# A change to a kernel

A Trainium2 kernel in Tile. Each change is traced through the code before it is run; then its result is given, and at the end why.

## The inputs

From the reference program:

~~~python
kernel_name = 'mk_conv_preact_d2_conv_nchw256_c8e142'
def setup_inputs(seed: int = 0):
    np.random.seed(seed)
    _w = jnp.asarray
    def _rec_inputs():
        import jax
        import jax.numpy as jnp
        _gk = jax.random.key(seed)
        x = -0.0003482 + 1 * jax.random.normal(jax.random.fold_in(_gk, 1), (8, 256, 96, 96), jnp.float32)
        return x
    x = _rec_inputs()
    def _L0_conv_setup():
        import jax, jax.numpy as jnp
        import numpy as np
        NUM_HEADS = 8
        EPS = 1e-12
        def pconv(x, w, b=None):
            y = jnp.einsum('bchw,oc->bohw', x, w)
            if b is not None:
                y = y + b[None, :, None, None]
            return y
        def l2_normalize_lastdim(z):
            n = jnp.sqrt(jnp.sum(jnp.real(z * jnp.conj(z)), axis=-1, keepdims=True))
            return z / jnp.maximum(n, EPS)
        key = jax.random.key(seed)
        ks = jax.random.split(key, 9)
        b, c, h, w = (8, 256, 96, 96)
        scale = 0.02
        x = jax.random.normal(ks[0], (b, c, h, w), dtype=jnp.float32)
        w1 = jax.random.normal(ks[1], (c, c), dtype=jnp.float32) * scale
        b1 = jax.random.normal(ks[2], (c,), dtype=jnp.float32) * scale
        w2 = jax.random.normal(ks[3], (c, c), dtype=jnp.float32) * scale
        b2 = jax.random.normal(ks[4], (c,), dtype=jnp.float32) * scale
        w3 = jax.random.normal(ks[5], (c, c), dtype=jnp.float32) * scale
        b3 = jax.random.normal(ks[6], (c,), dtype=jnp.float32) * scale
        w_out = jax.random.normal(ks[7], (c, c), dtype=jnp.float32) * scale
        temperature = jnp.ones((NUM_HEADS, 1, 1), dtype=jnp.float32)
        return {'x': x, 'w1': w1, 'b1': b1, 'w2': w2, 'b2': b2, 'w3': w3, 'b3': b3, 'w_out': w_out, 'temperature': temperature}
    _L0_conv_all = _L0_conv_setup()
    _L0_conv_in = {k: v for k, v in _L0_conv_all.items() if k in ('w1', 'b1', 'w2', 'b2', 'w3', 'b3', 'w_out', 'temperature', )}
    del _L0_conv_all
    def _L1_conv_setup():
        import jax, jax.numpy as jnp
        import numpy as np
        EPS = 1e-06
        key = jax.random.key(seed)
        ks = jax.random.split(key, 7)
        B, C, H, W = (8, 256, 128, 128)
        ratio = 8
        d = C // ratio
        x = jax.random.normal(ks[0], (B, C, H, W), dtype=jnp.float32)
        Wq = jax.random.normal(ks[1], (d, C), dtype=jnp.float32) * 0.05
        bq = jax.random.normal(ks[2], (d,), dtype=jnp.float32) * 0.05
        Wk = jax.random.normal(ks[3], (d, C), dtype=jnp.float32) * 0.05
        bk = jax.random.normal(ks[4], (d,), dtype=jnp.float32) * 0.05
        Wv = jax.random.normal(ks[5], (C, C), dtype=jnp.float32) * 0.05
        bv = jax.random.normal(ks[6], (C,), dtype=jnp.float32) * 0.05
        return {'x': x, 'Wq': Wq, 'bq': bq, 'Wk': Wk, 'bk': bk, 'Wv': Wv, 'bv': bv}
    _L1_conv_all = _L1_conv_setup()
    _L1_conv_in = {k: v for k, v in _L1_conv_all.items() if k in ('Wq', 'bq', 'Wk', 'bk', 'Wv', 'bv', )}
    del _L1_conv_all
    return {
        "x": x,
        "L0_conv_w1": _L0_conv_in["w1"],
        "L0_conv_b1": _L0_conv_in["b1"],
        "L0_conv_w2": _L0_conv_in["w2"],
        "L0_conv_b2": _L0_conv_in["b2"],
        "L0_conv_w3": _L0_conv_in["w3"],
        "L0_conv_b3": _L0_conv_in["b3"],
        "L0_conv_w_out": _L0_conv_in["w_out"],
        "L0_conv_temperature": _L0_conv_in["temperature"],
        "L1_conv_Wq": _L1_conv_in["Wq"],
        "L1_conv_bq": _L1_conv_in["bq"],
        "L1_conv_Wk": _L1_conv_in["Wk"],
        "L1_conv_bk": _L1_conv_in["bk"],
        "L1_conv_Wv": _L1_conv_in["Wv"],
        "L1_conv_bv": _L1_conv_in["bv"],
    }
~~~

## The kernel

This version passes the check below. Parts that the changes do not touch are left out, as marked.

~~~python
from contextlib import ExitStack
from math import pi, sin
import concourse.bass as bass
import concourse.tile as tile
from concourse import mybir
from concourse.masks import make_identity
from concourse._compat import with_exitstack
F32 = mybir.dt.float32
AF = mybir.ActivationFunctionType
ALU = mybir.AluOpType
AX = mybir.AxisListType
P = 128
KC = 2
HEAD = 32
D = 32
ROWS = 8
TR = 4
NZ = 33
NH = 8
GN_EPS = 1e-5
NORM_EPS = 1e-12
KSUM_EPS = 1e-6
@with_exitstack
def two_layer_kernel(ctx: ExitStack, tc: tile.TileContext, x, w1t, b1, w2t, b2, w3, b3, wot, temp,
                     wqt, bq, wkt, bk, wvt, bv, gavg, gmat, tmat, out):
    nc = tc.nc
    B, C, H, W = x.shape
    HW = H * W
    NT = H // ROWS
    TW = ROWS * W
    CH = 384
    PR = CH // W
    NC = HW // CH
    NB = 4
    NS = NC // NB
    assert C == KC * P and H == W and TW == 2 * CH and NT == 2 * NS and NC == 2 * NT and W <= P and PR == TR
    const = ctx.enter_context(tc.tile_pool(name="const", bufs=1))
    one = ctx.enter_context(tc.tile_pool(name="one", bufs=1))
    two = ctx.enter_context(tc.tile_pool(name="two", bufs=2))
    ring = ctx.enter_context(tc.tile_pool(name="ring", bufs=4))
    psum = ctx.enter_context(tc.tile_pool(name="psum", bufs=5, space=bass.MemoryType.PSUM))
    dram = ctx.enter_context(tc.tile_pool(name="dram", bufs=1, space=bass.MemoryType.DRAM))
    pacc = ctx.enter_context(tc.tile_pool(name="pacc", bufs=3, space=bass.MemoryType.PSUM))
    x_v = x.rearrange("b (k p) h w -> b p k (h w)", p=P)
    out_v = out.rearrange("b (k p) h w -> b p k (h w)", p=P)
    arenas = [const.tile([P, KC, HW], F32, name=f"arena{i}") for i in range(2)]
    def x_of(b):
        return arenas[b % 2]
    def y_of(b):
        return arenas[1 - b % 2]
    def x_col(h):
        if h < H // 2:
            t, r = divmod(h, PR)
        elif h == H // 2:
            t, r = 0, 2 * PR - 1
        else:
            t = (H - h) // PR
            r = 2 * PR - 1 - (H - h) % PR
        return ((NT - 1 - t) * ROWS + r) * W
    def chunk_rows(c):
        t, half = NT - 1 - c // 2, c % 2
        if not half:
            return [(PR * t, PR)]
        return [(H - PR * t - PR + 1, PR)] if t else [(H - PR + 1, PR - 1), (H // 2, 1)]
    def acc_tile(name):
        return pacc.tile([P, 512], F32, tag="acc", name=name)
    def ring_tile(name):
        return ring.tile([P, 6 * C], F32, tag="ring", name=name)
    def ps_tile(name):
        return psum.tile([P, 512], F32, tag="ps", name=name)
    def load_x(b, t):
        for c in (2 * (NT - 1 - t), 2 * (NT - 1 - t) + 1):
            for h, n in chunk_rows(c):
                nc.sync.dma_start(out=x_of(b)[:, :, x_col(h):x_col(h) + n * W], in_=x_v[b, :, :, h * W:(h + n) * W])
# ... lines 75 to 79 left out
    ident = const.tile([P, P], F32, name="ident")
    make_identity(nc, ident)
    ones = const.tile([P, P], F32, name="ones")
    nc.vector.memset(ones, 1.0)
    mask4 = const.tile([P, D + 4], F32, name="mask4")
    nc.vector.memset(mask4, 0.0)
    gsel = const.tile([P, NZ, 4], F32, name="gsel")
    nc.vector.memset(gsel, 0.0)
    esel = const.tile([P, 4], F32, name="esel")
# ... lines 89 to 94 left out
    rep4 = const.tile([P, P], F32, name="rep4")
# ... lines 96 to 98 left out
    sel8 = const.tile([P, 8 * D], F32, name="sel8")
    nc.vector.tensor_copy(sel8.rearrange("p (i d) -> p i d", d=D), rep4[:, 0:8].unsqueeze(2).to_broadcast([P, 8, D]))
    NX = 6
    xT = const.tile([P, NX, 2, C + 2], F32, name="xT")
    nc.vector.memset(xT, 1.0)
    turn = [0, 0]
    def xt_slot(sums=False):
        turn[sums] += 1
        return xT[:, NX - 2 + turn[1] % 2 if sums else turn[0] % (NX - 2)]
    at = const.tile([P, KC, NZ + 3, NH], F32, name="at")
    nc.vector.memset(at, 0.0)
    gavg_sb = const.tile([P, P], F32, name="gavg_sb")
# ... lines 111 to 118 left out
    half = const.tile([P, 1], F32, name="half")
    nc.vector.memset(half, 1.0)
    nc.vector.memset(half[0:W], 0.5 ** 0.5)
    epsb = const.tile([P, 1], F32, name="epsb")
    nc.vector.memset(epsb, GN_EPS)
    wo = const.tile([P, KC, C], F32, name="wo")
    wo_v = wot.rearrange("(n q) o -> q n o", q=HEAD)
    wv = const.tile([P, KC, C], F32, name="wv")
    nc.scalar.dma_start(out=wv, in_=wvt.rearrange("(k p) o -> p k o", p=P))
    wkq0 = const.tile([P, KC, 2, D], F32, name="wkq0")
    for c, v in enumerate((wkt, wqt)):
        nc.scalar.dma_start(out=wkq0[:, :, c, :], in_=v.rearrange("(k p) o -> p k o", p=P))
    b12col = const.tile([P, 4], F32, name="b12col")
    b3col = const.tile([P, KC], F32, name="b3col")
    bkq4 = const.tile([P, 2], F32, name="bkq4")
    tcol = const.tile([P, KC], F32, name="tcol")
# ... lines 135 to 149 left out
    csn = const.tile([P, 3, H], F32, name="csn")
    N = H // 2
# ... lines 152 to 157 left out
    rt = dram.tile([H, 2 * W], F32, name="rt")
# ... lines 159 to 172 left out
    def window(h):
        v = rt[h:h + TR, 1:1 + W]
        return bass.AP(v.tensor, v.offset, [[1, W], [2 * W, TR], [1, W]])
    def stats_chunk(st, b, c):
        for k in range(KC):
            nc.vector.bn_stats(out=st[:, k, c, :], in_=x_of(b)[:, k, c * CH:(c + 1) * CH])
    def new_stats(name):
        return two.tile([P, KC, NC, 6], F32, tag="st", name=name)
    def group_norm(st, name):
        mv = two.tile([P, KC, 2], F32, tag="mv", name=f"mv_{name}")
# ... lines 183 to 189 left out
        dm = two.tile([P, KC], F32, tag="dm", name=f"dm_{name}")
        nc.vector.tensor_sub(dm, mv[:, :, 0], pm[:, 0:KC])
        dv = two.tile([P, KC], F32, tag="dv", name=f"dv_{name}")
        nc.scalar.activation(dv, dm, AF.Square)
        nmean = two.tile([P, KC], F32, tag="nmean", name=f"nmean_{name}")
# ... lines 195 to 197 left out
        sd = two.tile([P, KC], F32, tag="sd", name=f"sd_{name}")
        nc.scalar.activation(sd, pv[:, 0:KC], AF.Sqrt, bias=epsb)
        rstd = two.tile([P, KC], F32, tag="rstd", name=f"rstd_{name}")
        nc.vector.reciprocal(rstd, sd)
        return nmean, rstd, mv, dm
    def image(t):
        return t.rearrange("p k (h w) -> p k h w", w=W)
    def even_odd(b, u):
        nr = PR if u < NT else 1
        t = ring_tile(f"eo_{b}_{u}").rearrange("p (c k n) -> p c k n", c=2, k=KC)
        x_t = image(x_of(b))
        rows = [PR * u + i for i in range(nr)]
        if u in (0, NT):
            parts = [(0, 1)] + ([(1, nr)] if nr > 1 else [])
        else:
            parts = [(0, nr)]
        for lo, hi in parts:
            n = hi - lo
            ra = x_col(rows[lo]) // W
            rp = x_col((H - rows[lo]) % H) // W
            back = slice(rp, rp - n if rp >= n else None, -1)
            for c in range(2):
                eng = nc.vector if u in (0, 1, NT) or b == 0 and u % 2 else nc.gpsimd
                op = (eng.tensor_add, eng.tensor_sub)[c]
                pop = (nc.gpsimd.tensor_add, nc.gpsimd.tensor_sub)[c]
                d = t[:, c, :, 0:nr * W].rearrange("p k (h w) -> p k h w", w=W)
                op(d[:, :, lo:hi, 1:W], x_t[:, :, ra:ra + n, 1:W], x_t[:, :, back, W - 1:0:-1])
                pop(d[:, :, lo:hi, 0:1], x_t[:, :, ra:ra + n, 0:1], x_t[:, :, back, 0:1])
        return t, nr * W
    s0 = {}
    def pair_sums(b):
        st0 = new_stats(f"st0_{b}")
        acc = [acc_tile(f"acc{c}_{b}") for c in range(2)]
        def products(t, np_, first, last):
            for c in range(2):
                for m in range(KC):
                    mm = nc.tensor.matmul(acc[c][:, m * C:m * C + (KC - m) * P], lhsT=t[0:np_, c, m * P:(m + 1) * P],
                                          rhs=t[0:np_, c, m * P:C], start=(first and m == 0), stop=(last and c == 1),
                                          skip_group_check=True)
                    if first and m:
                        tc.keep_in_program_order(mm)
        pending, first = None, True
        us = [*range(NT - 1, -1, -1), NT]
        ahead = even_odd(b, us[0])
        for u in us:
            eo, cols = ahead
            for i in range(0, cols, P):
                if i == 0 and u < NT:
                    ahead = even_odd(b, u - 1 if u else NT)
                np_ = min(P, cols - i)
                pt = ps_tile(f"eoT_{b}_{u}_{i}")
                for c in range(2):
                    for k in range(KC):
                        nc.tensor.transpose(pt[0:np_, c * C + k * P:c * C + (k + 1) * P], eo[:, c, k, i:i + np_], ident)
                t = xt_slot(True)
                weight = half[0:np_] if u in (0, NT) and i == 0 else 1.0
                nc.scalar.activation(t[0:np_, :, 0:C], pt[0:np_, :].rearrange("p (c n) -> p c n", c=2), AF.Copy,
                                     scale=weight)
                if pending is not None:
                    products(*pending, first, False)
                    first = False
                pending = (t, np_)
                if b and u < NT and i:
                    stats_chunk(st0, b, 2 * (NT - 1 - u) + i // P - 1)
                yield
        if not b:
            for c in range(NC):
                stats_chunk(st0, b, c)
        s0[b] = st0, acc, products, pending
    y0 = {}
    m0 = {}
    def attention(b):
        st0, acc, products, pending = s0.pop(b)
# ... lines 271 to 273 left out
        nc.sync.dma_start(out=wl[:, :, 2 * C:3 * C], in_=w3.rearrange("(k p) i -> p k i", p=P))
        w12, w3n = wl[:, :, 0:2 * C], wl[:, :, 2 * C:3 * C]
        nmean, rstd, mv, dm = yield from group_norm(st0, f"a{b}")
        pm = ps_tile(f"mu_{b}")
        for k in range(KC):
            nc.tensor.matmul(pm[0:1, k * P:(k + 1) * P], lhsT=mv[:, k, 0:1], rhs=ident, start=True, stop=True)
        scr = [ring_tile(f"scr{i}_{b}") for i in range(3)]
        mu = scr[0][0:1, 4 * C:6 * C].rearrange("p (c n) -> p c n", c=2)
        nc.vector.tensor_copy(mu[:, 0, :], pm[0:1, 0:C])
        nc.vector.tensor_scalar_mul(mu[:, 1, :], mu[:, 0, :], -2.0 * HW)
        nc.vector.tensor_mul(dm, dm, rstd)
        yield 2
        pb = ps_tile(f"qkm_{b}")
        for k in range(KC):
            nc.tensor.matmul(pb[0:1, :], lhsT=dm[:, k:k + 1], rhs=w12[:, k, :], start=(k == 0), stop=False,
                             skip_group_check=True)
        for k in range(4):
            nc.tensor.matmul(pb[0:1, k * P:(k + 1) * P], lhsT=b12col[:, k:k + 1], rhs=ident, start=False, stop=(k == 3),
                             skip_group_check=True)
        yield 1
        qkm = scr[1][0:1, :].rearrange("p (c n) -> p c n", c=3)
        nc.scalar.copy(qkm[:, 0, :], pb[0:1, :])
        nc.vector.tensor_scalar_mul(qkm[:, 1, :], qkm[:, 0, :], 2.0 * HW)
        nc.vector.tensor_mul(qkm[:, 2, :], qkm[:, 0, :], qkm[:, 1, :])
        for m in range(KC):
            nc.tensor.matmul(acc[0][:, m * C:m * C + (KC - m) * P], lhsT=mu[:, 1, m * P:(m + 1) * P],
                             rhs=mu[:, 0, m * P:C], start=False, stop=False, skip_group_check=True)
        products(*pending, False, True)
        yield 1
        CW = 3 * P
        odd = scr[2][:, 4 * C:4 * C + CW]
        nc.scalar.copy(odd, acc[1][:, 0:CW])
        cov = scr[2][:, 0:4 * C].rearrange("p (c n) -> p c n", c=2)
        nc.vector.tensor_add(cov[:, 0, 0:CW], acc[0][:, 0:CW], odd)
        nc.vector.tensor_sub(cov[:, 1, 0:CW], acc[0][:, 0:CW], odd)
        yield 2
        pt = ps_tile(f"covT_{b}")
        for c in range(2):
            nc.tensor.transpose(pt[:, c * P:(c + 1) * P], cov[:, c, P:2 * P], ident)
# ... lines 313 to 315 left out
        def block(c, k, m):
            i = (0, 1, 3, 2)[2 * k + m] * P
            return cov[:, c, i:i + P]
        yield 2
        prod = scr[0][:, 0:4 * C].rearrange("p (k n) -> p k n", k=KC)
        for m in range(KC):
            pv = ps_tile(f"cw_{b}_{m}")
            for k in range(KC):
                nc.tensor.matmul(pv, lhsT=block(0, k, m), rhs=w12[:, k, :], start=(k == 0), stop=(k == KC - 1))
            nc.vector.scalar_tensor_tensor(prod[:, m, :], in0=pv, scalar=rstd[:, m:m + 1], in1=w12[:, m, :],
                                           op0=ALU.mult, op1=ALU.mult)
            yield 1
        pu = ps_tile(f"cw2_{b}")
        for m in range(KC):
            for k in range(KC):
                nc.tensor.matmul(pu[:, m * C:(m + 1) * C], lhsT=block(1, k, m), rhs=w12[:, k, C:2 * C],
                                 start=(k == 0), stop=(k == KC - 1))
        cw2 = scr[2][:, 4 * C:6 * C].rearrange("p (k n) -> p k n", k=KC)
        for m in range(KC):
            nc.scalar.activation(cw2[:, m, :], pu[:, m * C:(m + 1) * C], AF.Copy, scale=rstd[:, m:m + 1])
        yield 2
        pl = ps_tile(f"lg_{b}")
        lg = [pl[:, m * P:(m + 1) * P] for m in range(KC)]
        for m in range(KC):
            r = slice(m * P, (m + 1) * P)
            for k in range(KC):
                nc.tensor.matmul(lg[m], lhsT=w12[:, k, r], rhs=cw2[:, k, r], start=(k == 0), stop=False)
            nc.tensor.matmul(lg[m], lhsT=qkm[:, 1, r], rhs=qkm[:, 0, C + m * P:C + (m + 1) * P],
                             start=False, stop=True)
            yield 1
        pk = ps_tile(f"ssk_{b}")
        for k in range(KC):
            nc.tensor.matmul(pk[:, 0:C], lhsT=ones, rhs=prod[:, k, C:2 * C], start=(k == 0), stop=False)
        nc.tensor.matmul(pk[:, 0:C], lhsT=ones[0:1, :], rhs=qkm[:, 2, C:2 * C], start=False, stop=True)
        rk = scr[0][:, 4 * C:5 * C]
        nc.scalar.activation(rk, pk[:, 0:C], AF.Sqrt, scale=0.5 * HW)
        nc.vector.tensor_scalar_max(rk, rk, NORM_EPS)
        nc.vector.reciprocal(rk, rk)
        yield 1
        pq = ps_tile(f"ssq_{b}")
        for m in range(KC):
            r = slice(m * P, (m + 1) * P)
            for k in range(KC):
                nc.tensor.matmul(pq[:, m:m + 1], lhsT=prod[:, k, r], rhs=ones[:, 0:1], start=(k == 0), stop=False)
            nc.tensor.matmul(pq[:, m:m + 1], lhsT=qkm[:, 2, r], rhs=ones[0:1, 0:1], start=False, stop=True)
        rq = one.tile([P, KC], F32, tag="rq", name=f"rq_{b}")
        nc.scalar.activation(rq, pq[:, 0:KC], AF.Sqrt, scale=0.5 * HW)
        nc.vector.tensor_scalar_max(rq, rq, NORM_EPS)
        nc.vector.reciprocal(rq, rq)
        nc.vector.scalar_tensor_tensor(rq, in0=rq, scalar=0.5 * HW, in1=tcol, op0=ALU.mult, op1=ALU.mult)
        yield 3
        for m in range(KC):
            l = two.tile([P, HEAD], F32, tag="l", name=f"l_{b}_{m}")
            for j in range(4):
                s = slice(32 * j, 32 * j + 32)
                nc.vector.tensor_mul(l[s, :], lg[m][s, s], rk[s, m * P + 32 * j:m * P + 32 * j + 32])
            nc.vector.tensor_scalar_mul(l, l, rq[:, m:m + 1])
            nmax = two.tile([P, 1], F32, tag="nmax", name=f"nmax_{b}_{m}")
            nc.vector.reduce_max(nmax, l, axis=AX.X, negate=True)
            ssum = two.tile([P, 1], F32, tag="ssum", name=f"ssum_{b}_{m}")
            nc.scalar.activation(l, l, AF.Exp, bias=nmax, accum_out=ssum)
            nc.vector.reciprocal(ssum, ssum)
            sbd = scr[0][:, 5 * C + m * P:5 * C + (m + 1) * P]
            nc.gpsimd.memset(sbd, 0.0)
            for j in range(4):
                s = slice(32 * j, 32 * j + 32)
                nc.vector.tensor_scalar_mul(sbd[s, s], l[s, :], ssum[s, :])
            yield (5, 2)[m]
            pa = ps_tile(f"at_{b}_{m}")
            nc.tensor.matmul(pa[:, 0:4 * NZ], lhsT=sbd, rhs=gsel.rearrange("p n h -> p (n h)"), start=True, stop=True)
            nc.vector.tensor_copy(at[:, m, 0:NZ, 4 * m:4 * m + 4], pa[:, 0:4 * NZ].rearrange("p (n h) -> p n h", h=4))
            nc.vector.tensor_add(at[:, m, 16, 4 * m:4 * m + 4], esel, pa[:, 64:68])
        yield 1
        MZ = (NZ + 3) * NH
        mz = one.tile([P, KC, MZ], F32, tag="wbig", name=f"mz_{b}")
        for k in range(KC):
            pm = ps_tile(f"mz_{b}_{k}")
            for m in range(KC):
                nc.tensor.matmul(pm[:, 0:MZ], lhsT=w3n[:, m, k * P:(k + 1) * P],
                                 rhs=at[:, m].rearrange("p n h -> p (n h)"), start=(m == 0), stop=(m == KC - 1))
            nc.vector.tensor_scalar_mul(mz[:, k, :], pm[:, 0:MZ], rstd[:, k:k + 1])
            yield 1
        m0[b] = mz, nmean
    def columns(t, k, c, j):
        return t[:, k, c * P:(c + 1) * P] if c < 2 else t[:, k, 2 * P:2 * P + 32]
    def blocks(c):
        return [slice(0, P)] if c < 2 else [slice(32 * j, 32 * j + 32) for j in range(4)]
    def rotate(b):
        y = image(y_of(b))
        ys = one.tile([P, KC, H + 1], F32, tag="ys", name=f"ys_{b}")
        def turned(h, xt, tm):
            pu = ps_tile(f"y_{b}_{h}")
            for r in range(2):
                for k in range(KC):
                    o = (r * KC + k) * (W + 1)
                    nc.tensor.matmul(pu[:, o:o + W + 1], lhsT=xt[0:W, r, k * P:(k + 1) * P], rhs=tm[:, h % TR + r, :],
                                     start=True, stop=True)
            src = pu[:, 0:2 * KC * (W + 1)].rearrange("p (r k w) -> p k w r", r=2, k=KC)
            nc.vector.tensor_copy(y[:, :, :, h:h + 2], src[:, :, W - 1::-1, :])
            nc.vector.tensor_copy(ys[:, :, h:h + 2], src[:, :, W, :])
        def load_r(h):
            tm = two.tile([W, TR, W + 1], F32, tag="tm", name=f"tm_{b}_{h}")
            (nc.scalar if b else nc.sync).dma_start(out=tm[:, :, 0:W], in_=window(h))
            nc.gpsimd.tensor_copy(tm[:, :, W:W + 1], csn[0:W, 2, h:h + TR].unsqueeze(2))
            return tm
        pending = None
        last = (0, H // 2, H - TR)
        groups = [*(g for g in range(0, H, TR) if g not in last), *last]
        tm = load_r(groups[0])
        for h in [g + i for g in groups for i in range(0, TR, 2)]:
            pt = ps_tile(f"xr_{b}_{h}")
            for r in range(2):
                o = x_col(h + r)
                for k in range(KC):
                    nc.tensor.transpose(pt[0:W, r * C + k * P:r * C + (k + 1) * P], x_of(b)[:, k, o:o + W], ident)
            xt = xt_slot()
            nc.scalar.copy(xt[0:W, :, 0:C], pt[0:W, :].rearrange("p (r n) -> p r n", r=2))
            if pending is not None:
                turned(*pending)
            if h % TR == 0 and h != groups[-1]:
                ahead = load_r(groups[groups.index(h) + 1])
            pending = (h, xt, tm)
            if h % TR:
                tm = ahead
            yield
        turned(*pending)
        y0[b] = ys
    st1s = {}
    def images(b):
        mz, nmean = m0.pop(b)
        ys = y0.pop(b)
        x, y = x_of(b), y_of(b)
        nc.vector.tensor_copy(ys[:, :, H:H + 1], nmean.unsqueeze(2))
        pg = ps_tile(f"zs_{b}")
        for c in range(3):
            for j, r in enumerate(blocks(c)):
                for k in range(KC):
                    mm = nc.tensor.matmul(pg[r, c * (H + 1):(c + 1) * (H + 1)], lhsT=columns(mz, k, c, j), rhs=ys[:, k, :],
                                          start=(c == 0 and k == 0), stop=False, skip_group_check=True)
                    if c or k:
                        tc.keep_in_program_order(mm)
        atf = at.rearrange("p m n h -> p m (n h)")
        for c in range(3):
            for j, r in enumerate(blocks(c)):
                for k in range(KC):
                    nc.tensor.matmul(pg[r, c * (H + 1) + H:(c + 1) * (H + 1)], lhsT=columns(atf, k, c, j),
                                     rhs=b3col[:, k:k + 1], start=False, stop=(k == KC - 1), skip_group_check=True)
        beta = one.tile([P, 3], F32, tag="beta", name=f"beta_{b}")
        nc.vector.tensor_copy(beta.unsqueeze(2), pg[:, 0:3 * (H + 1)].rearrange("p (c h) -> p c h", c=3)[:, :, H:H + 1])
        sg = one.tile([P, 3, H], F32, tag="sg", name=f"sg_{b}")
        for c in range(3):
            nc.vector.scalar_tensor_tensor(sg[:, c, :], in0=csn[:, 1, :], scalar=beta[:, c:c + 1],
                                           in1=pg[:, c * (H + 1):c * (H + 1) + H], op0=ALU.mult, op1=ALU.add)
        tab = one.tile([P, 5, H], F32, tag="tab", name=f"tab_{b}")
        for i, (c, o, op) in enumerate(((0, 1, ALU.add), (0, 1, ALU.subtract), (1, 0, ALU.subtract), (1, 0, ALU.add))):
            nc.vector.scalar_tensor_tensor(tab[:, i, :], in0=csn[:, 0, :], scalar=beta[:, c:c + 1], in1=sg[:, o, :],
                                           op0=ALU.mult, op1=op)
        nc.vector.tensor_scalar_mul(tab[:, 4, :], csn[:, 0, :], beta[:, 2:3])
        nc.vector.tensor_mul(sg[:, 2, :], sg[:, 2, :], sg[:, 2, :])
        st1 = new_stats(f"st1_{b}")
        def x_chunk(i):
            return 2 * (NT - 1 - i) if i < NT else 2 * (i - NT) + 1
        def apply(out, k, c, j, i):
            o = 0
            for h, n in chunk_rows(x_chunk(i)):
                mm = nc.tensor.matmul(out[:, o:o + n * W], lhsT=columns(mz, k, c, j), rhs=y[:, k, h * W:(h + n) * W],
                                      start=(k == 0 and o == 0), stop=(k == KC - 1), skip_group_check=True)
                if o and k == 0:
                    tc.keep_in_program_order(mm)
                o += n * W
        def project(i, e):
            c = x_chunk(i)
            n = slice(c * CH, (c + 1) * CH)
            for m in range(KC):
                po = acc_tile(f"po_{b}_{i}_{m}")
                for k in range(KC):
                    nc.tensor.matmul(po[:, 0:CH], lhsT=wo[:, k, m * P:(m + 1) * P], rhs=e[:, k, :],
                                     start=(k == 0), stop=(k == KC - 1))
                nc.vector.tensor_add(x[:, m, n], x[:, m, n], po[:, 0:CH])
            stats_chunk(st1, b, c)
        pending = []
        for i in range(NC):
            if i % 4 == 0:
                p16 = ps_tile(f"z16_{b}_{i}")
                for k in range(KC):
                    for j, r in enumerate(blocks(2)):
                        apply(p16[r], k, 2, j, i + j)
                v16 = two.tile([P, CH], F32, tag="v16", name=f"v16_{b}_{i}")
                v3 = v16.rearrange("p (q h) -> p q h", h=H)
                nc.vector.tensor_add(v3, p16[:, 0:CH].rearrange("p (q h) -> p q h", h=H),
                                     tab[:, 4, :].unsqueeze(1).to_broadcast([P, PR, H]))
                nc.scalar.activation(v16, v16, AF.Square)
                nc.gpsimd.tensor_add(v3, v3, sg[:, 2, :].unsqueeze(1).to_broadcast([P, PR, H]))
            if b + 1 < B and i % 2 and 3 <= i <= NT + 1:
                load_x(b + 1, NT - 1 - (i - 3) // 2)
            e = ring_tile(f"e_{b}_{i}").rearrange("p (t n) -> p t n", t=4)
            for c in range(2):
                pz = ps_tile(f"z_{b}_{i}_{c}")
                for k in range(KC):
                    apply(pz, k, c, 0, i)
                nc.vector.tensor_add(
                    e[:, 2 * c:2 * c + 2, :].rearrange("p t (q h) -> p t q h", h=H),
                    pz[:, 0:CH].rearrange("p (q h) -> p q h", h=H).unsqueeze(1).to_broadcast([P, 2, PR, H]),
                    tab[:, 2 * c:2 * c + 2, :].unsqueeze(2).to_broadcast([P, 2, PR, H]))
            nc.scalar.activation(e, e, AF.Square)
            nc.gpsimd.tensor_add(e[:, 0:2, :], e[:, 0:2, :], e[:, 2:4, :])
            nc.scalar.activation(e[:, 0:2, :], e[:, 0:2, :], AF.Sqrt)
            nc.scalar.activation(e[0:NH, 1, :], v16[32 * (i % 4):32 * (i % 4) + NH, :], AF.Sqrt)
            pending.append((i, e))
            if len(pending) > 2:
                project(*pending.pop(0))
        for p in pending:
            yield 1.5
            project(*p)
        st1s[b] = st1
    l1 = {}
    def layer1(b):
# ... lines 533 to 536 left out
        nmean, rstd, _, _ = yield from group_norm(st1, f"b{b}")
        wkq = one.tile([P, KC, 2, D], F32, tag="wkq", name=f"wkq_{b}")
        wvs = one.tile([P, KC, C], F32, tag="wbig", name=f"wvs_{b}")
        for k in range(KC):
            nc.vector.tensor_scalar_mul(wkq[:, k], wkq0[:, k], rstd[:, k:k + 1])
        pb = ps_tile(f"l1b_{b}")
# ... lines 543 to 547 left out
        bkqs = one.tile([P, 2], F32, tag="bkqs", name=f"bkqs_{b}")
# ... lines 549 to 551 left out
        def kq(c, s):
            k, i = ((s // 2, s % 2) if s < 4 else (0, s - 2)) if c == 0 else ((1, s + 2) if s < 4 else (0, s))
            o = HW - NS * CH + i * CH
            return y_of(b)[:, k, o:o + CH]
# ... lines 556 to 580 left out
        def softplus(c, s):
            n = slice(s * CH, (s + 1) * CH)
            z, e = kq(c, s), ex[:, c, n]
            u = two.tile([P, CH], F32, tag="v16", name=f"spu_{b}_{c}_{s}")
            nc.vector.tensor_scalar_add(u, e, 1.0)
            nc.vector.scalar_tensor_tensor(e, in0=u, scalar=1.0, in1=e, op0=ALU.subtract, op1=ALU.subtract)
            nc.scalar.activation(u, u, AF.Ln, bias=zero)
            nc.vector.tensor_sub(z, z, e)
            nc.vector.tensor_add(z, z, u)
        kx = acc_tile(f"kx_{b}")
        def add_kx(i, xt, kT):
            for j in range(NB):
                nc.tensor.matmul(kx[32 * j:32 * j + 32, 0:C + 1], lhsT=kT[:, 32 * j:32 * j + 32],
                                 rhs=xt[j // 2][:, j % 2, 0:C + 1], start=(i == 0), stop=(i == NS * CH // P - 1))
# ... lines 595 to 631 left out
        pt = ps_tile(f"kxT_{b}")
# ... lines 633 to 635 left out
        ksum = one.tile([P, 1], F32, tag="ksum", name=f"ksum_{b}")
        nc.vector.tensor_copy(ksum, pt[:, C:C + 1])
        kse = one.tile([P, 1], F32, tag="kse", name=f"kse_{b}")
# ... lines 639 to 644 left out
        pd = ps_tile(f"den_{b}")
        for t in range(2):
            for g in range(4):
                nc.tensor.matmul(pd[32 * g:32 * g + 32, 0:CH], lhsT=kse4[:, 4 - 4 * t:4 - 4 * t + 32],
                                 rhs=kq(1, 4 * t + g if 4 * t + g < NS else g), start=(t == 0), stop=(t == 1))
        rec = two.tile([P, CH], F32, tag="v16", name=f"rec_{b}")
        nc.vector.reciprocal(rec, pd[:, 0:CH])
        pa = ps_tile(f"am_{b}")
        for k in range(KC):
            nc.tensor.matmul(pa[:, 0:C], lhsT=kxT[:, k, :], rhs=wvs[:, k, :], start=(k == 0), stop=(k == KC - 1))
        am = own[:, 3 * C + 4:4 * C + 4]
        nc.vector.scalar_tensor_tensor(am, in0=bvs, scalar=ksum, in1=pa[:, 0:C], op0=ALU.mult, op1=ALU.add)
        yield 1
        l1[b] = x, kq, rec, am
    def output(b, x, kq, rec, am):
        def normalize(s):
            t, g = divmod(s, 4)
            pd = acc_tile(f"rec_{b}_{s}")
            nc.tensor.matmul(pd[:, 0:CH], lhsT=sel8[32 * g:32 * g + 32, t * P:(t + 1) * P], rhs=rec[32 * g:32 * g + 32],
                             start=True, stop=True)
            nc.vector.tensor_mul(kq(1, s), kq(1, s), pd[:, 0:CH])
        normalize(0)
        for s in range(NS):
            if s + 1 < NS:
                normalize(s + 1)
            for m in range(KC):
                po = []
                for j in range(NB):
                    ps = ps_tile(f"o_{b}_{s}_{m}_{j}")
                    jj = slice(32 * j, 32 * j + 32)
                    nc.tensor.matmul(ps[:, 0:CH], lhsT=am[jj, m * P:(m + 1) * P], rhs=kq(1, s)[jj], start=True, stop=True)
                    po.append(ps)
                for j in range(NB):
                    r = slice((NB * s + j) * CH, (NB * s + j + 1) * CH)
                    if j < NB - 1:
                        nc.vector.tensor_add(x[:, m, r], x[:, m, r], po[j][:, 0:CH])
                    else:
                        t = two.tile([P, CH], F32, tag="v16", name=f"po_{b}_{s}_{m}_{j}")
                        nc.scalar.copy(t, po[j][:, 0:CH])
                        nc.gpsimd.tensor_add(x[:, m, r], x[:, m, r], t)
                yield 1
            if b + 1 < B and s in (1, NS - 1):
                load_x(b + 1, NT // 4 - 2 - s // 2 // 2)
            for j in range(NB):
                for h, n_ in chunk_rows(NB * s + j):
                    nc.sync.dma_start(out=out_v[b, :, :, h * W:(h + n_) * W], in_=x[:, :, x_col(h):x_col(h) + n_ * W])
    def weave(stage, other):
        due = 0
        for n in stage:
            due += n
            while due >= 1:
                next(other, None)
                due -= 1
    def finish(stage):
        for _ in stage:
            pass
    finish(pair_sums(0))
    turns = rotate(0)
    for b in range(B):
        with tc.manual_schedule(engines={mybir.EngineType.PE}):
            weave(attention(b), turns)
        finish(turns)
        sums = pair_sums(b + 1) if b + 1 < B else iter(())
        weave(images(b), sums)
        weave(layer1(b), sums)
        with tc.manual_schedule(engines={mybir.EngineType.PE, mybir.EngineType.DVE, mybir.EngineType.Pool, mybir.EngineType.SP}):
            weave(output(b, *l1.pop(b)), sums)
            if b + 1 < B:
                turns = rotate(b + 1)
                finish(sums)
_OUT = ((8, 256, 96, 96), 'float32')
def kernel(x, L0_conv_w1, L0_conv_b1, L0_conv_w2, L0_conv_b2, L0_conv_w3, L0_conv_b3, L0_conv_w_out,
# ... lines 717 to 722 left out
    def t(a):
        return _np.ascontiguousarray(_np.asarray(a).T)
# ... lines 725 to 745 left out
    for name, a in ins:
        a = _np.ascontiguousarray(a)
        arrays[f"in_{name}_dram"] = a
        args.append(nc.dram_tensor(f"in_{name}_dram", a.shape, _mybir.dt.from_np(a.dtype),
                                   kind="ExternalInput").ap())
    shape, dtype = _OUT
    args.append(nc.dram_tensor("out_0_dram", shape, _mybir.dt.from_np(_np.dtype(dtype)),
# ... lines 753 to 758 left out
~~~

## The check

Each version is built for the chip and then run in the instruction-level simulator with its race detector on. The run must end, and the outputs must be finite and agree with the reference within bounds. A version can fail by a data race, a semaphore race, a deadlock, NaN or inf, wrong values, a read of memory that it has not written, or a refusal by the build. The simulator fills memory that was never written with NaN and refuses most reads of bytes that still belong to an earlier tile. Tile gives a tile its slot at its first write; tiles of one tag take their slots in the order in which the code first writes them, while other ready work may be reordered; a deadlock over slots is found when the kernel is built. The race detector takes semaphore waits and drains, with what follows from them, as order. Queue order serves between TensorE's matmuls and transposes, except in the row-tile case below; on another engine it does not order a compute instruction's write after an earlier compute instruction's read, whatever the distance. It also counts as data races, when nothing orders them, two engines on one PSUM bank and 32-partition quadrant, reads included; two matmuls from different row tiles of one tiling mode into one bank and quadrant; and two Pool instructions in which different Q7 cores both read or both write the same 16 partitions, the cores being counted from each operand's start partition. A wait on an engine's compute instruction covers its earlier compute instructions. Most reads of SBUF or PSUM bytes last written under another tensor's name are refused, padding included.

## Change 1, to the kernel above

~~~diff
--- before.py
+++ after.py
@@ -37,6 +37,7 @@
     const = ctx.enter_context(tc.tile_pool(name="const", bufs=1))
     one = ctx.enter_context(tc.tile_pool(name="one", bufs=1))
     two = ctx.enter_context(tc.tile_pool(name="two", bufs=2))
+    four = ctx.enter_context(tc.tile_pool(name="four", bufs=4))
     ring = ctx.enter_context(tc.tile_pool(name="ring", bufs=4))
     psum = ctx.enter_context(tc.tile_pool(name="psum", bufs=5, space=bass.MemoryType.PSUM))
     dram = ctx.enter_context(tc.tile_pool(name="dram", bufs=1, space=bass.MemoryType.DRAM))
@@ -238,12 +239,13 @@
                         tc.keep_in_program_order(mm)
         pending, first = None, True
         us = [*range(NT - 1, -1, -1), NT]
-        ahead = even_odd(b, us[0])
-        for u in us:
-            eo, cols = ahead
+        ahead = [even_odd(b, us.pop(0))]
+        for u in range(NT - 1, -2, -1):
+            u %= NT + 1
+            eo, cols = ahead.pop(0)
             for i in range(0, cols, P):
-                if i == 0 and u < NT:
-                    ahead = even_odd(b, u - 1 if u else NT)
+                while i == 0 and us and len(ahead) < (2 if b and u in (NT - 3, NT - 4) else 1):
+                    ahead.append(even_odd(b, us.pop(0)))
                 np_ = min(P, cols - i)
                 pt = ps_tile(f"eoT_{b}_{u}_{i}")
                 for c in range(2):
@@ -285,16 +287,20 @@
         yield 2
         pb = ps_tile(f"qkm_{b}")
         for k in range(KC):
-            nc.tensor.matmul(pb[0:1, :], lhsT=dm[:, k:k + 1], rhs=w12[:, k, :], start=(k == 0), stop=False,
-                             skip_group_check=True)
-        for k in range(4):
-            nc.tensor.matmul(pb[0:1, k * P:(k + 1) * P], lhsT=b12col[:, k:k + 1], rhs=ident, start=False, stop=(k == 3),
-                             skip_group_check=True)
+            for m in range(KC):
+                nc.tensor.matmul(pb[32 * m:32 * m + 1, 0:2 * P], lhsT=dm[:, k:k + 1],
+                                 rhs=w12[:, k, :].rearrange("p (c n) -> p c n", c=2)[:, :, m * P:(m + 1) * P],
+                                 start=(k == 0), stop=False, skip_group_check=True)
+        for c in range(2):
+            for m in range(KC):
+                nc.tensor.matmul(pb[32 * m:32 * m + 1, c * P:(c + 1) * P], lhsT=b12col[:, KC * c + m:KC * c + m + 1],
+                                 rhs=ident, start=False, stop=(c == 1), skip_group_check=True)
         yield 1
-        qkm = scr[1][0:1, :].rearrange("p (c n) -> p c n", c=3)
-        nc.scalar.copy(qkm[:, 0, :], pb[0:1, :])
-        nc.vector.tensor_scalar_mul(qkm[:, 1, :], qkm[:, 0, :], 2.0 * HW)
-        nc.vector.tensor_mul(qkm[:, 2, :], qkm[:, 0, :], qkm[:, 1, :])
+        qkm = [scr[1][32 * m:32 * m + 1, 0:6 * P].rearrange("p (i c n) -> p i c n", i=3, c=2) for m in range(KC)]
+        for m in range(KC):
+            nc.scalar.copy(qkm[m][:, 0], pb[32 * m:32 * m + 1, 0:2 * P].rearrange("p (c n) -> p c n", c=2))
+            nc.vector.tensor_scalar_mul(qkm[m][:, 1], qkm[m][:, 0], 2.0 * HW)
+            nc.vector.tensor_mul(qkm[m][:, 2], qkm[m][:, 0], qkm[m][:, 1])
         for m in range(KC):
             nc.tensor.matmul(acc[0][:, m * C:m * C + (KC - m) * P], lhsT=mu[:, 1, m * P:(m + 1) * P],
                              rhs=mu[:, 0, m * P:C], start=False, stop=False, skip_group_check=True)
@@ -324,6 +330,9 @@
                 nc.tensor.matmul(pv, lhsT=block(0, k, m), rhs=w12[:, k, :], start=(k == 0), stop=(k == KC - 1))
             nc.vector.scalar_tensor_tensor(prod[:, m, :], in0=pv, scalar=rstd[:, m:m + 1], in1=w12[:, m, :],
                                            op0=ALU.mult, op1=ALU.mult)
+            r = slice(32 * m, 32 * m + 1)
+            part = prod[r, 0, :].rearrange("p (c n) -> p c n", c=2)[:, :, m * P:(m + 1) * P]
+            nc.vector.tensor_add(part, part, qkm[m][:, 2])
             yield 1
         pu = ps_tile(f"cw2_{b}")
         for m in range(KC):
@@ -334,19 +343,16 @@
         for m in range(KC):
             nc.scalar.activation(cw2[:, m, :], pu[:, m * C:(m + 1) * C], AF.Copy, scale=rstd[:, m:m + 1])
         yield 2
-        pl = ps_tile(f"lg_{b}")
-        lg = [pl[:, m * P:(m + 1) * P] for m in range(KC)]
+        lg = [acc_tile(f"lg{m}_{b}")[:, 0:P] for m in range(KC)]
         for m in range(KC):
             r = slice(m * P, (m + 1) * P)
             for k in range(KC):
                 nc.tensor.matmul(lg[m], lhsT=w12[:, k, r], rhs=cw2[:, k, r], start=(k == 0), stop=False)
-            nc.tensor.matmul(lg[m], lhsT=qkm[:, 1, r], rhs=qkm[:, 0, C + m * P:C + (m + 1) * P],
-                             start=False, stop=True)
+            nc.tensor.matmul(lg[m], lhsT=qkm[m][:, 1, 0], rhs=qkm[m][:, 0, 1], start=False, stop=True)
             yield 1
         pk = ps_tile(f"ssk_{b}")
         for k in range(KC):
-            nc.tensor.matmul(pk[:, 0:C], lhsT=ones, rhs=prod[:, k, C:2 * C], start=(k == 0), stop=False)
-        nc.tensor.matmul(pk[:, 0:C], lhsT=ones[0:1, :], rhs=qkm[:, 2, C:2 * C], start=False, stop=True)
+            nc.tensor.matmul(pk[:, 0:C], lhsT=ones, rhs=prod[:, k, C:2 * C], start=(k == 0), stop=(k == KC - 1))
         rk = scr[0][:, 4 * C:5 * C]
         nc.scalar.activation(rk, pk[:, 0:C], AF.Sqrt, scale=0.5 * HW)
         nc.vector.tensor_scalar_max(rk, rk, NORM_EPS)
@@ -356,8 +362,7 @@
         for m in range(KC):
             r = slice(m * P, (m + 1) * P)
             for k in range(KC):
-                nc.tensor.matmul(pq[:, m:m + 1], lhsT=prod[:, k, r], rhs=ones[:, 0:1], start=(k == 0), stop=False)
-            nc.tensor.matmul(pq[:, m:m + 1], lhsT=qkm[:, 2, r], rhs=ones[0:1, 0:1], start=False, stop=True)
+                nc.tensor.matmul(pq[:, m:m + 1], lhsT=prod[:, k, r], rhs=ones[:, 0:1], start=(k == 0), stop=(k == KC - 1))
         rq = one.tile([P, KC], F32, tag="rq", name=f"rq_{b}")
         nc.scalar.activation(rq, pq[:, 0:KC], AF.Sqrt, scale=0.5 * HW)
         nc.vector.tensor_scalar_max(rq, rq, NORM_EPS)
@@ -386,6 +391,16 @@
             nc.vector.tensor_copy(at[:, m, 0:NZ, 4 * m:4 * m + 4], pa[:, 0:4 * NZ].rearrange("p (n h) -> p n h", h=4))
             nc.vector.tensor_add(at[:, m, 16, 4 * m:4 * m + 4], esel, pa[:, 64:68])
         yield 1
+        pg = ps_tile(f"b3_{b}")
+        atf = at.rearrange("p m n h -> p m (n h)")
+        for c in range(3):
+            for j, r in enumerate(blocks(c)):
+                for k in range(KC):
+                    nc.tensor.matmul(pg[r, c:c + 1], lhsT=columns(atf, k, c, j), rhs=b3col[:, k:k + 1],
+                                     start=(c == 0 and k == 0), stop=(k == KC - 1), skip_group_check=True)
+        beta = one.tile([P, 3], F32, tag="beta", name=f"beta_{b}")
+        nc.vector.tensor_copy(beta, pg[:, 0:3])
+        yield 1
         MZ = (NZ + 3) * NH
         mz = one.tile([P, KC, MZ], F32, tag="wbig", name=f"mz_{b}")
         for k in range(KC):
@@ -395,7 +410,7 @@
                                  rhs=at[:, m].rearrange("p n h -> p (n h)"), start=(m == 0), stop=(m == KC - 1))
             nc.vector.tensor_scalar_mul(mz[:, k, :], pm[:, 0:MZ], rstd[:, k:k + 1])
             yield 1
-        m0[b] = mz, nmean
+        m0[b] = mz, nmean, beta
     def columns(t, k, c, j):
         return t[:, k, c * P:(c + 1) * P] if c < 2 else t[:, k, 2 * P:2 * P + 32]
     def blocks(c):
@@ -403,46 +418,53 @@
     def rotate(b):
         y = image(y_of(b))
         ys = one.tile([P, KC, H + 1], F32, tag="ys", name=f"ys_{b}")
-        def turned(h, xt, tm):
-            pu = ps_tile(f"y_{b}_{h}")
-            for r in range(2):
-                for k in range(KC):
-                    o = (r * KC + k) * (W + 1)
-                    nc.tensor.matmul(pu[:, o:o + W + 1], lhsT=xt[0:W, r, k * P:(k + 1) * P], rhs=tm[:, h % TR + r, :],
-                                     start=True, stop=True)
-            src = pu[:, 0:2 * KC * (W + 1)].rearrange("p (r k w) -> p k w r", r=2, k=KC)
-            nc.vector.tensor_copy(y[:, :, :, h:h + 2], src[:, :, W - 1::-1, :])
-            nc.vector.tensor_copy(ys[:, :, h:h + 2], src[:, :, W, :])
         def load_r(h):
-            tm = two.tile([W, TR, W + 1], F32, tag="tm", name=f"tm_{b}_{h}")
+            tm = four.tile([W, TR, W + 1], F32, tag="tm", name=f"tm_{b}_{h}")
             (nc.scalar if b else nc.sync).dma_start(out=tm[:, :, 0:W], in_=window(h))
             nc.gpsimd.tensor_copy(tm[:, :, W:W + 1], csn[0:W, 2, h:h + TR].unsqueeze(2))
             return tm
-        pending = None
+        def step(h, turned):
+            if h is not None:
+                pt = ps_tile(f"xr_{b}_{h}")
+            if turned is not None:
+                g, gt, tm = turned
+                pu = ps_tile(f"y_{b}_{g}")
+            for r in range(2):
+                for k in range(KC):
+                    if h is not None:
+                        o = x_col(h + r)
+                        nc.tensor.transpose(pt[0:W, r * C + k * P:r * C + (k + 1) * P], x_of(b)[:, k, o:o + W], ident)
+                    if turned is not None:
+                        o = (r * KC + k) * (W + 1)
+                        nc.tensor.matmul(pu[:, o:o + W + 1], lhsT=gt[0:W, r, k * P:(k + 1) * P], rhs=tm[:, g % TR + r, :],
+                                         start=True, stop=True)
+            if turned is not None:
+                src = pu[:, 0:2 * KC * (W + 1)].rearrange("p (r k w) -> p k w r", r=2, k=KC)
+                nc.vector.tensor_copy(y[:, :, :, g:g + 2], src[:, :, W - 1::-1, :])
+                nc.vector.tensor_copy(ys[:, :, g:g + 2], src[:, :, W, :])
+            if h is not None:
+                xt = xt_slot()
+                nc.scalar.copy(xt[0:W, :, 0:C], pt[0:W, :].rearrange("p (r n) -> p r n", r=2))
+                return xt
         last = (0, H // 2, H - TR)
         groups = [*(g for g in range(0, H, TR) if g not in last), *last]
-        tm = load_r(groups[0])
+        tms = [load_r(g) for g in groups[0:2]]
+        pending = []
         for h in [g + i for g in groups for i in range(0, TR, 2)]:
-            pt = ps_tile(f"xr_{b}_{h}")
-            for r in range(2):
-                o = x_col(h + r)
-                for k in range(KC):
-                    nc.tensor.transpose(pt[0:W, r * C + k * P:r * C + (k + 1) * P], x_of(b)[:, k, o:o + W], ident)
-            xt = xt_slot()
-            nc.scalar.copy(xt[0:W, :, 0:C], pt[0:W, :].rearrange("p (r n) -> p r n", r=2))
-            if pending is not None:
-                turned(*pending)
-            if h % TR == 0 and h != groups[-1]:
-                ahead = load_r(groups[groups.index(h) + 1])
-            pending = (h, xt, tm)
-            if h % TR:
-                tm = ahead
+            if h % TR == 0:
+                i = groups.index(h)
+                tm = tms.pop(0)
+                if i + 2 < len(groups):
+                    tms.append(load_r(groups[i + 2]))
+            xt = step(h, pending.pop(0) if len(pending) == 2 else None)
+            pending.append((h, xt, tm))
             yield
-        turned(*pending)
+        for p in pending:
+            step(None, p)
         y0[b] = ys
     st1s = {}
     def images(b):
-        mz, nmean = m0.pop(b)
+        mz, nmean, beta = m0.pop(b)
         ys = y0.pop(b)
         x, y = x_of(b), y_of(b)
         nc.vector.tensor_copy(ys[:, :, H:H + 1], nmean.unsqueeze(2))
@@ -451,27 +473,22 @@
             for j, r in enumerate(blocks(c)):
                 for k in range(KC):
                     mm = nc.tensor.matmul(pg[r, c * (H + 1):(c + 1) * (H + 1)], lhsT=columns(mz, k, c, j), rhs=ys[:, k, :],
-                                          start=(c == 0 and k == 0), stop=False, skip_group_check=True)
+                                          start=(c == 0 and k == 0), stop=(k == KC - 1), skip_group_check=True)
                     if c or k:
                         tc.keep_in_program_order(mm)
-        atf = at.rearrange("p m n h -> p m (n h)")
+        nc.vector.tensor_add(beta.unsqueeze(2), beta.unsqueeze(2),
+                             pg[:, 0:3 * (H + 1)].rearrange("p (c h) -> p c h", c=3)[:, :, H:H + 1])
+        sg = [xT[:, 1, 1, 0:H], xT[:, 1, 1, H:2 * H], xT[:, 2, 0, 0:H]]
         for c in range(3):
-            for j, r in enumerate(blocks(c)):
-                for k in range(KC):
-                    nc.tensor.matmul(pg[r, c * (H + 1) + H:(c + 1) * (H + 1)], lhsT=columns(atf, k, c, j),
-                                     rhs=b3col[:, k:k + 1], start=False, stop=(k == KC - 1), skip_group_check=True)
-        beta = one.tile([P, 3], F32, tag="beta", name=f"beta_{b}")
-        nc.vector.tensor_copy(beta.unsqueeze(2), pg[:, 0:3 * (H + 1)].rearrange("p (c h) -> p c h", c=3)[:, :, H:H + 1])
-        sg = one.tile([P, 3, H], F32, tag="sg", name=f"sg_{b}")
-        for c in range(3):
-            nc.vector.scalar_tensor_tensor(sg[:, c, :], in0=csn[:, 1, :], scalar=beta[:, c:c + 1],
+            nc.vector.scalar_tensor_tensor(sg[c], in0=csn[:, 1, :], scalar=beta[:, c:c + 1],
                                            in1=pg[:, c * (H + 1):c * (H + 1) + H], op0=ALU.mult, op1=ALU.add)
-        tab = one.tile([P, 5, H], F32, tag="tab", name=f"tab_{b}")
+        tab = [xT[:, 0, c, 0:2 * H].rearrange("p (t h) -> p t h", t=2) for c in range(2)]
+        tab16 = xT[:, 1, 0, 0:H]
         for i, (c, o, op) in enumerate(((0, 1, ALU.add), (0, 1, ALU.subtract), (1, 0, ALU.subtract), (1, 0, ALU.add))):
-            nc.vector.scalar_tensor_tensor(tab[:, i, :], in0=csn[:, 0, :], scalar=beta[:, c:c + 1], in1=sg[:, o, :],
+            nc.vector.scalar_tensor_tensor(tab[i // 2][:, i % 2, :], in0=csn[:, 0, :], scalar=beta[:, c:c + 1], in1=sg[o],
                                            op0=ALU.mult, op1=op)
-        nc.vector.tensor_scalar_mul(tab[:, 4, :], csn[:, 0, :], beta[:, 2:3])
-        nc.vector.tensor_mul(sg[:, 2, :], sg[:, 2, :], sg[:, 2, :])
+        nc.vector.tensor_scalar_mul(tab16, csn[:, 0, :], beta[:, 2:3])
+        nc.vector.tensor_mul(sg[2], sg[2], sg[2])
         st1 = new_stats(f"st1_{b}")
         def x_chunk(i):
             return 2 * (NT - 1 - i) if i < NT else 2 * (i - NT) + 1
@@ -503,9 +520,9 @@
                 v16 = two.tile([P, CH], F32, tag="v16", name=f"v16_{b}_{i}")
                 v3 = v16.rearrange("p (q h) -> p q h", h=H)
                 nc.vector.tensor_add(v3, p16[:, 0:CH].rearrange("p (q h) -> p q h", h=H),
-                                     tab[:, 4, :].unsqueeze(1).to_broadcast([P, PR, H]))
+                                     tab16.unsqueeze(1).to_broadcast([P, PR, H]))
                 nc.scalar.activation(v16, v16, AF.Square)
-                nc.gpsimd.tensor_add(v3, v3, sg[:, 2, :].unsqueeze(1).to_broadcast([P, PR, H]))
+                nc.gpsimd.tensor_add(v3, v3, sg[2].unsqueeze(1).to_broadcast([P, PR, H]))
             if b + 1 < B and i % 2 and 3 <= i <= NT + 1:
                 load_x(b + 1, NT - 1 - (i - 3) // 2)
             e = ring_tile(f"e_{b}_{i}").rearrange("p (t n) -> p t n", t=4)
@@ -516,7 +533,7 @@
                 nc.vector.tensor_add(
                     e[:, 2 * c:2 * c + 2, :].rearrange("p t (q h) -> p t q h", h=H),
                     pz[:, 0:CH].rearrange("p (q h) -> p q h", h=H).unsqueeze(1).to_broadcast([P, 2, PR, H]),
-                    tab[:, 2 * c:2 * c + 2, :].unsqueeze(2).to_broadcast([P, 2, PR, H]))
+                    tab[c].unsqueeze(2).to_broadcast([P, 2, PR, H]))
             nc.scalar.activation(e, e, AF.Square)
             nc.gpsimd.tensor_add(e[:, 0:2, :], e[:, 0:2, :], e[:, 2:4, :])
             nc.scalar.activation(e[:, 0:2, :], e[:, 0:2, :], AF.Sqrt)
@@ -659,14 +676,16 @@
     def output(b, x, kq, rec, am):
         def normalize(s):
             t, g = divmod(s, 4)
-            pd = acc_tile(f"rec_{b}_{s}")
+            pd = ps_tile(f"rec_{b}_{s}")
             nc.tensor.matmul(pd[:, 0:CH], lhsT=sel8[32 * g:32 * g + 32, t * P:(t + 1) * P], rhs=rec[32 * g:32 * g + 32],
                              start=True, stop=True)
             nc.vector.tensor_mul(kq(1, s), kq(1, s), pd[:, 0:CH])
-        normalize(0)
+        for s in range(4):
+            normalize(s)
+        yield 1
+        for s in range(4, NS):
+            normalize(s)
         for s in range(NS):
-            if s + 1 < NS:
-                normalize(s + 1)
             for m in range(KC):
                 po = []
                 for j in range(NB):
@@ -703,7 +722,7 @@
     for b in range(B):
         with tc.manual_schedule(engines={mybir.EngineType.PE}):
             weave(attention(b), turns)
-        finish(turns)
+            finish(turns)
         sums = pair_sums(b + 1) if b + 1 < B else iter(())
         weave(images(b), sums)
         weave(layer1(b), sums)
~~~

### Trace

1. Hunks, in order.
- a. New pool `four`, bufs 4.
- b. `pair_sums`: `ahead` becomes a list, two deep at u = 9 and 8 for b > 0 (tag `ring`, arena reads).
- c. `pb` on PSUM partitions 0 and 32; `qkm[m]` in `scr[1]`.
- d. `qkm[m][:, 2]` added into `prod`.
- e. `lg` on tag `acc`; rank-1 matmuls into `pk` and `pq` removed.
- f. `b3_` matmuls and `beta` move into `attention`.
- g. `rotate`: two steps pending, `tm` in `four`.
- h. `images`: `sg`, `tab`, `tab16` inside `xT`.
- i. `normalize` on tag `ps`, all up front, one more yield.
- j. `finish(turns)` inside the PE manual schedule.

2. Loop of b. NT = 12, so u runs 11..0, then -1 % 13 = 12. Each u < 12 has 3 steps. For b > 0: u = 9 (step 7) issues eo8 and eo7, u = 8 issues eo6, u = 7 issues none, u = 6 (step 16) issues eo5 as before, u = 0 issues eo12. Every `pop(0)` finds an entry.

3. Are the early reads loaded? For u < 12, `even_odd(b, u)` reads rows 4u..4u+3 and their mirrors, and `x_col` puts both in tile t = u. `images` loads t = 11 − (i−3)//2 for i = 3, 5, .., 13, which is t = 11..6, before its first yield. Tiles 8, 7 and 6 are therefore written first.

4. Ring slots. At step 1, two `e` tiles plus eo11 and eo10 fill 4 slots, unchanged. In steps 7 to 12 three `eo` tiles are live, leaving one slot. The ring use of `layer1` is in lines left out.

5. Does the extra yield (i) outrun a load? eo1 is issued at step 28 and eo0 at step 31. `load_x` of t = 1 now follows 5 yields of `output` instead of 4, and t = 0 follows 13 instead of 12. With S steps taken before `output`, the passing code needs S ≤ 18 and the change needs S ≤ 17. `images` gives 3; the yields of `layer1` and `group_norm` are left out. One step of margin is spent.

6. `pb`. Both rows have `start=(k == 0)`: does the second clear the first? The Trainium skill, "PSUM — Partial Sum Buffer", states that a start clears bits for the bank only on the quadrants written. Partitions 0 and 32 lie in different quadrants. These matmuls are column tiles with K = 128 from partition 0, so no row tiles differ. Old column block k = 2c + m took `b12col[:, k]`; the new index is `KC * c + m`. Only ScalarE reads `pb`.

7. `qkm[m]` and `prod`. `qkm[m][:, 0]` is written by the copy on partition 32m before its reads. `prod[:, 0, :]` is written on all partitions at m = 0, so the m = 1 read of partition 32 finds data. Both inputs of the add start at 32m. Column c·256 + m·128 + n gains its term once, and `ones` sums over partitions and k, which equals the removed matmuls. `mu` sits at columns 1024..1535 of `scr[0]`, clear of `prod`.

8. `lg`. The last matmul for m = 1 has both operands at partition 32 (row tile 32); m = 0 uses row tile 0. One shared bank would be a race, but `acc_tile(f"lg{m}_{b}")` gives two live tiles and two banks. `acc0` and `acc1` are last read by the `cov` and `odd` lines earlier in the code, and no other `acc` tile is taken in `attention`, so 3 slots suffice. Reuse of the bank that `mu` wrote from row tile 0 waits on its release by VectorE, which waited on TensorE. The operands `[:, 1, 0]` (scaled q) and `[:, 0, 1]` (k) match the old slices.

9. `b3_`. Only c = 0, k = 0 starts, over 128 partitions, clearing all four quadrants. Columns 1 and 2 then overwrite at k = 0 and add at k = 1. No data overlap ties c = 1, 2 to the start, and no `keep_in_program_order` is called. Order comes from `tc.manual_schedule(engines={PE})` around `weave(attention(b), turns)`; the Trainium skill, "TensorE: Matmul & The Clock Gate", states that matmuls start and end in program order. `atf` has 36·8 = 288 columns, and `columns` reaches 288. All of `pg[:, 0:3]` is written. `beta` (one slot) is last read in `images(b)`, before `attention(b + 1)`. The add in `images` has one PSUM input and restores the old sum.

10. `rotate`. Steps one and two only transpose; step three turns the first h. Three `xt` slots of four are live. At the start of group i, groups i−1 (pending), i, i+1 and the new i+2 make 4 `tm` tiles. The slot of i−2 is freed by the previous step. The last load is at i = 21, and the tail turns the final two. `pt` and `pu` are first written in that order and freed within the step; with `pb` held over a yield, 3 of 5 banks are used.

11. `xT` reuse. `tab` takes slot 0 columns 0..191, `tab16` slot 1 half 0, `sg` slot 1 half 1 and slot 2 half 0: disjoint, and all below column 256, so the ones column survives. `sums` uses slots 4 and 5. `finish(turns)` precedes `images`, and Tile orders the writes after the reads of `rotate`. `sg[0]`, `sg[1]` are written before `tab` reads them. GpSimd reads `sg[2]` from SBUF at partition 0.

12. `normalize`. s = 0..3 use row tiles 0, 32, 64, 96 in four live `ps` tiles; the woven transpose takes the fifth. s = 4, 5 and the `o_` tiles wait on releases that come earlier in code. Each `kq(1, s)` is scaled once before use. No cycle appears.

13. SBUF bytes per partition, at 32-byte padding. Arenas 147456, ring 24576, `xT` 12384, other printed const tiles 12064, `one` 3776, `two` 6144, `four` 4·1568 = 6272: total 212672 against about 212,800, the roughly 208 KiB that the Trainium skill, "SBUF — State Buffer", gives as usable. The change adds 3136 and removes 1152 + 1920 = 3072, a net +64. The printed tiles leave only about 150 bytes; tiles in lines left out are not counted.

14. Weighing. No printed line gives a certain fault. Possible ones, in the order met: SBUF overflow from +64 bytes at build, a ring deadlock in steps 7 to 12 at build, a stale read by eo0 if S = 18. Each depends on lines left out. The riskiest printed access is the row-tile-32 matmul into `lg[1]`, closed by `acc_tile(f"lg{m}_{b}")`. The forecast is a pass, with moderate confidence.

Verdict before the run: it passes the check (chance of passing: 57 in 100).

### Result

The version passed the check. It also gave the right result on a Trainium2 chip.

## Why change 1 passed

A near version failed with a data race:

~~~text
PsumBankConflict: PSUM bank conflict (core 0): PE WRITE(lg_0_1067) and the earlier PE WRITE(lg_0_1067) both use PSUM bank 0, partitions 0-31, and nothing orders them: the earlier instruction is PE instruction #438 and engine PE is only synchronized with PE instructions through #427. PSUM collision: two Tensor Engine matmuls from different row tiles (stationary operands at SBUF partitions 0 and 32, tiling mode 32x128) write the same PSUM bank quadrant (partitions 0-127 and 0-127) without ordering. The PE array runs different row tiles of one tiling mode concurrently; on trn2 this is NRT error 1004 (PSUM_COLLISION) at 4 or more fp32 columns per matmul and silently wrong sums at 1-2 columns.
[cut]
~~~

From that version to this one:

~~~diff
--- before.py
+++ after.py
@@ -344,6 +344,5 @@
             nc.scalar.activation(cw2[:, m, :], pu[:, m * C:(m + 1) * C], AF.Copy, scale=rstd[:, m:m + 1])
         yield 2
-        pl = ps_tile(f"lg_{b}")
-        lg = [pl[:, m * P:(m + 1) * P] for m in range(KC)]
+        lg = [acc_tile(f"lg{m}_{b}")[:, 0:P] for m in range(KC)]
         for m in range(KC):
             r = slice(m * P, (m + 1) * P)
~~~

The most fragile place is the last matmul of each `lg` group. The change moves `qkm[m]` to partition `32 * m`, so `nc.tensor.matmul(lg[m], lhsT=qkm[m][:, 1, 0], rhs=qkm[m][:, 0, 1], start=False, stop=True)` has its stationary operand at partition 0 for m = 0 and at partition 32 for m = 1: two row tiles.

The message states the rule: the PE array runs different row tiles of one tiling mode concurrently, so two of them must not write one PSUM bank quadrant without ordering.

The near version kept `pl = ps_tile(f"lg_{b}")`, so both `lg[m]` were column ranges of one bank. Its message names two PE writes to `lg_0_1067` in bank 0, with stationary operands at partitions 0 and 32. The other matmuls into `lg` have K = 128 from partition 0, so in tiling mode 32x128 these are the two rank-1 matmuls, the later matmul coming after #438 while PE was synchronized only through #427. Disjoint columns give no protection.

In the earlier passing kernel the same `pl` was safe because `qkm = scr[1][0:1, :]` put both rank-1 matmuls in row tile 0, where queue order serves.

`lg = [acc_tile(f"lg{m}_{b}")[:, 0:P] for m in range(KC)]` makes two live tiles, hence two banks. The near version on a chip: not run.

The trace in hindsight. Step 8 decided it: it saw row tiles 0 and 32 and closed the conflict with `acc_tile(f"lg{m}_{b}")`, the line the near version lacks.

One detail of step 5 is off: it calls the yields of `layer1` left out, but the last `yield 1`, before `l1[b] = x, kq, rec, am`, is printed; the bounds on S do not change.

Steps 4, 5 and 13 rested on left-out lines: the ring use and yields of `layer1`, and the uncounted tiles. Step 9 assumed that `tc.manual_schedule` keeps program order on PE. The result settles the doubts about space and the ring: the build found space for the net 64 bytes and no ring deadlock; correct outputs in the simulator and on the chip are in line with no stale eo0 read and no lost `b3_` sum.

To carry over. When a change moves a small-K matmul's operands to another start partition (0 to 32), list every matmul of that tiling mode that writes the same PSUM bank and quadrant. Those from different row tiles need separate live PSUM tiles, or a wait or an explicit drain between them; separate columns are not enough.
